# A change to a kernel

A Trainium2 kernel in raw Bass. Each change is traced through the code before it is run; then its result is given, and at the end why.

## The inputs

The reference program's inputs, by name, type and shape:

~~~text
x: float32 [8, 512, 512]
ctx_1024: float32 [8, 512, 512]
mask_BxS2_ik1: int32 [8, 512]
g_xattn: float32 [1]
g_ffn: float32 [1]
L0_xattn_Wq: float32 [512, 512]
L0_xattn_Wk: float32 [512, 512]
L0_xattn_Wv: float32 [512, 512]
L0_ffn_weight: float32 [512, 512]
L0_ffn_gate_w: float32 [8, 512]
L0_ffn_lora_U: float32 [8, 16, 512]
L0_ffn_lora_V: float32 [8, 512, 16]
~~~

## The kernel

This version passes the check below. Lines that stand in the diff are not repeated here, as marked.

~~~python
from contextlib import ExitStack
import concourse.bass as bass
from concourse import mybir
F32 = mybir.dt.float32
F32R = mybir.dt.float32r
I32 = mybir.dt.int32
ALU = mybir.AluOpType
ACT = mybir.ActivationFunctionType
AX = mybir.AxisListType
P = 128
MASK_FILL = -99999.0
LN_EPS = 1e-5
DMA = 16
def flamingo_block(nc, x, ctx_t, mask, g_xattn, g_ffn, wq, wk, wv_t, ffn_t, lora_v, out):
    B, S, D = x.shape
    E, G = 8, 16
    ER = E * G
    C = D // P
    NT = S // P
    N_FFN = D + ER + E
    HALF = D // 2
    TILES = B * NT
    assert S == D == 512 and ER == P and ffn_t.shape[1] == N_FFN and lora_v.shape[0] == ER
    with ExitStack() as stack:
        def sb(name, shape, dt=F32):
            return stack.enter_context(nc.sbuf_tensor(name, shape, dt))
        def psum(name, shape):
            return stack.enter_context(nc.psum_tensor(name, shape, F32))
        def sem(name):
            return stack.enter_context(nc.semaphore(name))
        a_hl = sb("a_hl", [P, 2, C, D], F32R)
        wv_hl = sb("wv_hl", [P, 2, C, D], F32R)
        ffn_hl = sb("ffn_hl", [P, 2, C, N_FFN], F32R)
        lora_v_hl = sb("lora_v_hl", [P, 2, D], F32R)
        xn_t_hl = sb("xn_t_hl", [P, 2, C, S], F32R)
        q_t_hl = sb("q_t_hl", [P, 2, C, S], F32R)
        ctx_t_hl = sb("ctx_t_hl", [P, 2, C, S], F32R)
        v_hl = sb("v_hl", [P, 2, NT, D], F32R)
        p_t_hl = sb("p_t_hl", [P, 2, NT, P], F32R)
        x2_t_hl = sb("x2_t_hl", [P, 2, C, P], F32R)
        tg_t_hl = sb("tg_t_hl", [P, 2, P], F32R)
        wq_hl, wk_hl = v_hl, q_t_hl
        x_in = sb("x_in", [P, NT, D])
        x_res = sb("x_res", [P, NT, D])
        xn = sb("xn", [P, NT, D])
        ctx_raw = sb("ctx_raw", [P, C, S])
        mask_raw = sb("mask_raw", [P, S], I32)
        keep = sb("keep", [P, S])
        fill = sb("fill", [P, S])
        prob = sb("prob", [P, 2, S])
        x2 = sb("x2", [P, NT, D])
        x2n = sb("x2n", [P, 2, D])
        out_sb = sb("out_sb", [P, 2, D])
        stage = sb("stage", [P, C * D])
        stage_ffn = sb("stage_ffn", [P, C * (N_FFN - D) + D])
        wq_raw, wk_raw = x2, x_res
        ident = sb("ident", [P, P])
        minus_half = sb("minus_half", [P, 1])
        gains = sb("gains", [P, 2])
        tanh_g = sb("tanh_g", [P, 2])
        ln1_stats = sb("ln1_stats", [P, NT, 6])
        ln1_mv = sb("ln1_mv", [P, NT, 2])
        ln1_ve = sb("ln1_ve", [P, NT])
        ln1_rstd = sb("ln1_rstd", [P, NT])
        ln2_stats = sb("ln2_stats", [P, 6])
        ln2_mv = sb("ln2_mv", [P, 2, 2])
        ln2_ve = sb("ln2_ve", [P, 2])
        ln2_rstd = sb("ln2_rstd", [P, 2])
        neg_max = sb("neg_max", [P, 2])
        p_sum = sb("p_sum", [P, 2])
        p_inv = sb("p_inv", [P, 2])
        p_scale = sb("p_scale", [P, 2])
        gate_neg_max = sb("gate_neg_max", [P, 2])
        gate_exp = sb("gate_exp", [P, 2, E])
        gate_sum = sb("gate_sum", [P, 2])
        gate_inv = sb("gate_inv", [P, 2])
        tg = sb("tg", [P, 2, P])
        ps_score = psum("ps_score", [P, S])
# ... lines 79 to 91 stand in the diff
        q_mm, q_hi, q_lo = sem("q_mm"), sem("q_hi"), sem("q_lo")
        xn_t_mm, xn_t_hi, xn_t_lo = sem("xn_t_mm"), sem("xn_t_hi"), sem("xn_t_lo")
        ln1_stat, ln1_aggr, xn_ready = sem("ln1_stat"), sem("ln1_aggr"), sem("xn_ready")
        x_kept = sem("x_kept")
        ln1_var, ln1_pow = sem("ln1_var"), sem("ln1_pow")
        ctx_hi, ctx_lo, mask_ready = sem("ctx_hi"), sem("ctx_lo"), sem("mask_ready")
        score_mm, score_masked, score_max, exp_done = sem("score_mm"), sem("score_masked"), sem("score_max"), sem("exp_done")
        p_t_mm, p_t_hi, p_t_lo = sem("p_t_mm"), sem("p_t_hi"), sem("p_t_lo")
        p_inverted, p_scaled = sem("p_inverted"), sem("p_scaled")
        ctx_mm, x2_ready = sem("ctx_mm"), sem("x2_ready")
        ln2_stat, ln2_aggr, ln2_var, ln2_pow, x2n_ready = (
            sem("ln2_stat"), sem("ln2_aggr"), sem("ln2_var"), sem("ln2_pow"), sem("x2n_ready"))
        x2_t_mm, x2_t_hi, x2_t_lo = sem("x2_t_mm"), sem("x2_t_hi"), sem("x2_t_lo")
        ffn_mm, gate_max, gate_exped, gate_inverted, tg_ready = (
            sem("ffn_mm"), sem("gate_max"), sem("gate_exped"), sem("gate_inverted"), sem("tg_ready"))
        tg_t_mm, tg_t_hi, tg_t_lo = sem("tg_t_mm"), sem("tg_t_hi"), sem("tg_t_lo")
        lora_mm, out_ready = sem("lora_mm"), sem("out_ready")
        def tile(b, i, back=0):
            b, i = b + (i - back) // NT, (i - back) % NT
            if isinstance(b, int) and not 0 <= b < B:
                return None
# ... lines 113 to 120 stand in the diff
            engine.wait_ge(semaphore, value)
            engine.sem_inc(waits_passed, 1)
        block = stack.enter_context(nc.Block())
        @block.sync
        def _(sp):
            def load_x(b, j):
                sp.dma_start(x_in[:, j, :], x[b, j * P:(j + 1) * P, :]).then_inc(x_loaded[j], DMA)
            def load_ctx(b):
                sp.dma_start(ctx_raw[:, :, :], ctx_t[b].rearrange("(c p) k -> p c k", p=P)).then_inc(ctx_loaded, DMA)
            def load_mask(b):
                sp.dma_start(mask_raw[:, :], mask.rearrange("(b o) s -> b o s", o=1)[b].broadcast_to([P, S])).then_inc(mask_loaded, DMA)
            def step(b, i):
                last = tile(b, i, 3)
                if last is not None:
                    sp.wait_ge(out_ready, count(*last))
                    lb, li = last
                    sp.dma_start(out[lb, li * P:(li + 1) * P, :], out_sb[:, li % 2, :]).then_inc(stored[li % 2], DMA)
                if i == 0 and tile(b, 0, -NT) is not None:
                    sp.wait_ge(ctx_lo, b + 1)
                    load_ctx(b + 1)
                    sp.wait_ge(mask_ready, 2 * (b + 1))
                    load_mask(b + 1)
                    for j in range(NT):
# ... lines 144 to 154 stand in the diff
            sp.dma_start(gains[:, 1:2], g_ffn.rearrange("(a n) -> a n", a=1).broadcast_to([P, 1])).then_inc(gain_in, DMA)
# ... lines 156 to 162 stand in the diff
                step(0, i)
            with sp.Fori(1, B - 1) as b:
                for i in range(NT):
                    step(b, i)
            for i in range(NT + 3):
                step(B - 1, i)
            for s in range(2):
                sp.wait_ge(stored[s], DMA * TILES // 2)
        @block.gpsimd
        def _(pool):
            def keep_x(b, j):
                if isinstance(b, int) and b == 0:
                    pool.wait_ge(x_loaded[j], DMA)
                else:
                    pool.wait_ge(x_loaded[j], (b + 1) * DMA)
                    wait_apart(pool, x2_ready, count(b - 1, j))
                nc.gpsimd.tensor_copy(x_res[:, j, :], x_in[:, j, :]).then_inc(x_kept, 1)
            def ln1_power(b):
# ... lines 181 to 186 stand in the diff
                    pool.wait_ge(ln2_var, count(*t1))
                    nc.gpsimd.tensor_tensor(ln2_rstd[:, k:k + 1], ln2_ve[:, k:k + 1], minus_half[:, :], ALU.pow).then_inc(ln2_pow, 1)
# ... lines 189 to 196 stand in the diff
            nc.gpsimd.affine_select(out=ident[:, :], in_=ident[:, :], compare_op=ALU.not_equal, fill=1.0,
# ... lines 198 to 204 stand in the diff
                step(0, i)
            with pool.Fori(1, B - 1) as b:
                for i in range(NT):
                    step(b, i)
            for i in range(NT + 3):
                step(B - 1, i)
        @block.tensor
        def _(pe):
            def product(bank, lhs, rhs, cols, lhs_cols, k_chunks=C):
                for c in range(k_chunks):
                    for l, r in ((0, 0), (0, 1), (1, 0)):
                        mm = pe.matmul(bank, lhs[:, l, c, lhs_cols], rhs[:, r, c, cols],
                                       start=(c == 0 and l == r), stop=(c == k_chunks - 1 and l == 1))
                return mm
            def transposes(bank, tiles):
                for c, ap in enumerate(tiles):
                    mm = pe.transpose(bank[:, c * P:(c + 1) * P], ap, ident[:, :])
# ... lines 222 to 239 stand in the diff
                        pe.wait_ge(ctx_lo, b + 1)
                    if t1 is not None:
                        pe.wait_ge(score_masked, count(*t1))
# ... lines 243 to 256 stand in the diff
                        pe.wait_ge(v_lo, count(t1[0], NT - 1))
# ... lines 258 to 263 stand in the diff
                    for l, r in ((0, 0), (0, 1), (1, 0)):
                        for h in range(2):
                            mm = pe.matmul(bank[:, h, 0:HALF], tg_t_hl[:, l, :], lora_v_hl[:, r, h * HALF:(h + 1) * HALF],
                                           start=False, stop=(l == 1), skip_group_check=True)
                    mm.then_inc(lora_mm, 1)
# ... lines 269 to 335 stand in the diff
                step(0, i)
            with pe.Fori(1, B - 1) as b:
                for i in range(NT):
                    step(b, i)
            for i in range(NT + 3):
                step(B - 1, i)
        @block.scalar
        def _(act):
            def hi(ready, value, dst, src, done):
                act.wait_ge(ready, value)
# ... lines 346 to 399 stand in the diff
                for i in range(NT):
                    step(b, i)
            for i in range(NT + 3):
                step(B - 1, i)
        @block.vector
        def _(dve):
            def lo(ready, value, dst, src, high, done):
                dve.wait_ge(ready, value)
                nc.vector.tensor_tensor(dst, src, f32(high), ALU.subtract).then_inc(done, 1)
            def make_mask(b):
                dve.wait_ge(mask_loaded, (b + 1) * DMA)
                nc.vector.tensor_scalar(keep[:, :], mask_raw[:, :], 0, None, ALU.not_equal).then_inc(mask_ready, 1)
                nc.vector.tensor_scalar(fill[:, :], mask_raw[:, :], 0, MASK_FILL, ALU.is_equal, ALU.mult).then_inc(mask_ready, 1)
            def ln1_statistics(b, j):
                dve.wait_ge(x_loaded[j], (b + 1) * DMA)
                nc.vector.bn_stats(ln1_stats[:, j, :], x_in[:, j, :]).then_inc(ln1_stat, 1)
                wait_apart(dve, ln1_stat, count(b, j))
                nc.vector.bn_aggr(ln1_mv[:, j, :], ln1_stats[:, j, :]).then_inc(ln1_aggr, 1)
# ... lines 418 to 437 stand in the diff
                    dve.wait_ge(score_mm, count(*t0))
                    if i == 0:
                        dve.wait_ge(mask_ready, 2 * (b + 1))
                    nc.vector.tensor_tensor(prob[:, k, :], ps_score[:, :], keep[:, :], ALU.mult).then_inc(score_masked, 1)
                    wait_apart(dve, score_masked, count(*t0))
# ... lines 443 to 452 stand in the diff
                    dve.wait_ge(exp_done, count(*t1))
                    nc.vector.reciprocal(p_inv[:, k:k + 1], p_sum[:, k:k + 1]).then_inc(p_inverted, 1)
                    if isinstance(b1, int) and t1 == (0, 0):
                        dve.wait_ge(tanh_ready, 1)
                    dve.wait_ge(p_inverted, count(*t1))
                    nc.vector.tensor_scalar(p_scale[:, k:k + 1], p_inv[:, k:k + 1], tanh_g[:, 0:1], None, ALU.mult).then_inc(p_scaled, 1)
                    dve.wait_ge(x_kept, count(*t1))
                    dve.wait_ge(p_scaled, count(*t1))
                    dve.wait_ge(ctx_mm, count(*t1))
                    nc.vector.scalar_tensor_tensor(x2[:, i1, :], ps_ctx[:, :], p_scale[:, k:k + 1], x_res[:, i1, :],
                                                   ALU.mult, ALU.add).then_inc(x2_ready, 1)
                    dve.wait_ge(x2_ready, count(*t1))
                    nc.vector.bn_stats(ln2_stats[:, :], x2[:, i1, :]).then_inc(ln2_stat, 1)
                    wait_apart(dve, ln2_stat, count(*t1))
                    nc.vector.bn_aggr(ln2_mv[:, k, :], ln2_stats[:, :]).then_inc(ln2_aggr, 1)
                    dve.wait_ge(ln2_aggr, count(*t1))
                    nc.vector.tensor_scalar(ln2_ve[:, k:k + 1], ln2_mv[:, k, 1:2], LN_EPS, None, ALU.add).then_inc(ln2_var, 1)
                if t3 is not None:
                    b3, i3 = t3
                    dve.wait_ge(lora_mm, count(*t3))
                    before = tile(b, i, 5)
                    if before is not None:
                        dve.wait_ge(stored[i3 % 2], DMA * (before[0] * (NT // 2) + (before[1] // 2 + 1)))
                    nc.vector.scalar_tensor_tensor(out_sb[:, i3 % 2, :].rearrange("p (h n) -> p h n", h=2),
                                                   ps_ffn[i3 % 2][:, :, 0:HALF], tanh_g[:, 1:2],
                                                   x2[:, i3, :].rearrange("p (h n) -> p h n", h=2),
                                                   ALU.mult, ALU.add).then_inc(out_ready, 1)
                if t1 is not None:
                    k = t1[1] % 2
# ... lines 482 to 487 stand in the diff
                    dve.wait_ge(ffn_mm, count(*t2))
                    nc.vector.tensor_reduce(gate_neg_max[:, k:k + 1], ps_ffn[k][:, 1, n0:n0 + E], AX.X, ALU.max, negate=True).then_inc(gate_max, 1)
                    dve.wait_ge(gate_exped, count(*t2))
                    nc.vector.reciprocal(gate_inv[:, k:k + 1], gate_sum[:, k:k + 1]).then_inc(gate_inverted, 1)
                    dve.wait_ge(gate_inverted, count(*t2))
                    nc.vector.scalar_tensor_tensor(tg[:, k, :].rearrange("p (e r) -> p e r", e=E),
                                                   ps_ffn[k][:, 1, HALF:HALF + ER].rearrange("p (e r) -> p e r", e=E),
# ... lines 495 to 541 stand in the diff
                for i in range(NT):
                    step(b, i)
            for i in range(NT + 3):
                step(B - 1, i)
def kernel(x, ctx_1024, mask_BxS2_ik1, g_xattn, g_ffn, L0_xattn_Wq, L0_xattn_Wk, L0_xattn_Wv,
           L0_ffn_weight, L0_ffn_gate_w, L0_ffn_lora_U, L0_ffn_lora_V):
    import numpy as np
    import concourse.bacc as bacc
    from concourse.bass_utils import run_bass_kernel_spmd
    arr = lambda a: np.ascontiguousarray(np.asarray(a))
    E, R, D = L0_ffn_lora_U.shape
    arrays = {
        "x": arr(x),
        "ctx_t": arr(np.asarray(ctx_1024).transpose(0, 2, 1)),
        "mask": arr(mask_BxS2_ik1),
        "g_xattn": arr(g_xattn),
        "g_ffn": arr(g_ffn),
        "wq": arr(L0_xattn_Wq),
        "wk": arr(L0_xattn_Wk),
        "wv_t": arr(np.asarray(L0_xattn_Wv).T),
        "ffn_t": arr(np.concatenate([np.asarray(L0_ffn_weight), np.asarray(L0_ffn_lora_U).reshape(E * R, D),
                                     np.asarray(L0_ffn_gate_w)]).T),
        "lora_v": arr(np.asarray(L0_ffn_lora_V).transpose(0, 2, 1).reshape(E * R, -1)),
    }
    nc = bacc.Bacc("TRN2", target_bir_lowering=False, num_devices=1)
    args = [nc.dram_tensor(f"in_{n}", a.shape, mybir.dt.from_np(a.dtype), kind="ExternalInput").ap() for n, a in arrays.items()]
    out = nc.dram_tensor("out", arrays["x"].shape, F32, kind="ExternalOutput").ap()
    flamingo_block(nc, *args, out)
    r = run_bass_kernel_spmd(nc, [{f"in_{n}": a for n, a in arrays.items()}], core_ids=[0])
    return r.results[0]["out"]
~~~

## The check

Each version is built for the chip and then run in the instruction-level simulator with its race detector on. The run must end, and the outputs must be finite and agree with the reference within bounds. A version can fail by a data race, a semaphore race, a deadlock, NaN or inf, wrong values, a read of memory that it has not written, or a refusal by the build. The simulator fills memory that was never written with NaN and refuses most reads of bytes that still belong to an earlier tile.

## Change 1, to the kernel above

~~~diff
--- before.py
+++ after.py
@@ -79,13 +79,15 @@
         ps_ctx = psum("ps_ctx", [P, D])
         ps_work = [psum("ps_work0", [P, 512]), psum("ps_work1", [P, 512])]
         ps_ffn = [psum("ps_ffn0", [P, 2, 512]), psum("ps_ffn1", [P, 2, 512])]
-        wq_in, wk_in, wv_in, ffn_in, lora_in, gain_in = map(sem, ("wq_in", "wk_in", "wv_in", "ffn_in", "lora_in", "gain_in"))
+        wqk_in = [sem(f"wqk_in{c}") for c in range(C)]
+        wv_in, ffn_in, lora_in, gain_in = map(sem, ("wv_in", "ffn_in", "lora_in", "gain_in"))
         x_loaded = [sem(f"x_loaded{j}") for j in range(NT)]
         ctx_loaded, mask_loaded = sem("ctx_loaded"), sem("mask_loaded")
         stored = [sem("stored0"), sem("stored1")]
         waits_passed = sem("waits_passed")
         ident_zeroed, consts_ready = sem("ident_zeroed"), sem("consts_ready")
         tanh_ready = sem("tanh_ready")
+        wqk_hi, wqk_lo = sem("wqk_hi"), sem("wqk_lo")
         weight_hi, weight_lo = sem("weight_hi"), sem("weight_lo")
         a_mm, a_hi, a_lo = sem("a_mm"), sem("a_hi"), sem("a_lo")
         v_mm, v_hi, v_lo = sem("v_mm"), sem("v_hi"), sem("v_lo")
@@ -113,8 +115,24 @@
             return b, i
         def count(b, i):
             return b * NT + (i + 1)
-        def halves(ap):
-            return ap[:, 0], ap[:, 1]
+        WORK = (0, 1, 1, 0)
+        XN_WORK = (0, 0, 1, 1)
+        def p_t_bank(step):
+            return ps_work[WORK[step % NT]]
+        def x2_t_bank(step):
+            return ps_work[1 - WORK[step % NT]]
+        def v_bank(k):
+            return ps_work[(k + 1) % 2]
+        def q_bank(c):
+            return ps_work[c % 2]
+        def xn_t_bank(b, j):
+            if isinstance(b, int) and b == 0:
+                return (ps_score[:, :], ps_ctx[:, :], ps_ffn[0][:, 0, :], ps_ffn[0][:, 1, :])[j]
+            return ps_work[XN_WORK[j]][:, :]
+        def a_bank(m):
+            return ps_ffn[m // 2][:, m % 2, :]
+        def values_of(b):
+            return (2, 3) if isinstance(b, int) and b == 0 else (0, 1, 2, 3)
         def f32(ap):
             return ap.bitcast(F32)
         def wait_apart(engine, semaphore, value):
@@ -144,11 +162,12 @@
                         sp.wait_ge(x_kept, count(b, j))
                         sp.wait_ge(xn_ready, count(b, j))
                         load_x(b + 1, j)
-            sp.dma_start(wk_raw[:, :, :], wk.rearrange("(c p) n -> p c n", p=P)).then_inc(wk_in, DMA)
-            sp.dma_start(wq_raw[:, :, :], wq.rearrange("(c p) n -> p c n", p=P)).then_inc(wq_in, DMA)
+            for c in range(C):
+                for raw, w in ((wk_raw, wk), (wq_raw, wq)):
+                    sp.dma_start(raw[:, c, :], w[c * P:(c + 1) * P, :]).then_inc(wqk_in[c], DMA)
+            load_ctx(0)
             for j in range(NT):
                 load_x(0, j)
-            load_ctx(0)
             load_mask(0)
             sp.dma_start(stage[:, :].rearrange("p (c n) -> p c n", c=C), wv_t.rearrange("(c p) n -> p c n", p=P)).then_inc(wv_in, DMA)
             sp.dma_start(gains[:, 0:1], g_xattn.rearrange("(a n) -> a n", a=1).broadcast_to([P, 1])).then_inc(gain_in, DMA)
@@ -156,7 +175,7 @@
             sp.dma_start(stage_ffn[:, 0:C * (N_FFN - D)].rearrange("p (c n) -> p c n", c=C),
                          ffn_t[:, D:].rearrange("(c p) n -> p c n", p=P)).then_inc(lora_in, DMA)
             sp.dma_start(stage_ffn[:, C * (N_FFN - D):], lora_v).then_inc(lora_in, DMA)
-            sp.wait_ge(weight_lo, 3)
+            sp.wait_ge(weight_lo, 1)
             sp.dma_start(stage[:, :].rearrange("p (c n) -> p c n", c=C),
                          ffn_t[:, 0:D].rearrange("(c p) n -> p c n", p=P)).then_inc(ffn_in, DMA)
             for i in range(NT):
@@ -181,6 +200,8 @@
                 pool.wait_ge(ln1_var, b + 1)
                 nc.gpsimd.tensor_tensor(ln1_rstd[:, :], ln1_ve[:, :], minus_half[:, :].broadcast_to([P, NT]), ALU.pow).then_inc(ln1_pow, 1)
             def step(b, i):
+                if i == 1 and tile(b, 0, -NT) is not None:
+                    ln1_power(b + 1)
                 t1 = tile(b, i, 1)
                 if t1 is not None:
                     k = t1[1] % 2
@@ -189,8 +210,6 @@
                 kept = tile(b, i, -(NT - 1))
                 if kept is not None and not (isinstance(b, int) and b == 0 and i == 0):
                     keep_x(*kept)
-                if i == 1 and tile(b, 0, -NT) is not None:
-                    ln1_power(b + 1)
             nc.gpsimd.memset(ident[:, :], 0.0).then_inc(ident_zeroed, 1)
             nc.gpsimd.memset(minus_half[:, :], -0.5).then_inc(consts_ready, 1)
             pool.wait_ge(ident_zeroed, 1)
@@ -198,7 +217,7 @@
                                     base=0, pattern=[[-1, P]], channel_multiplier=1).then_inc(consts_ready, 1)
             pool.wait_ge(consts_ready, 2)
             ln1_power(0)
-            pool.wait_ge(weight_lo, 1)
+            pool.wait_ge(wqk_lo, 2 * C)
             for j in range(NT):
                 keep_x(0, j)
             for i in range(NT):
@@ -222,18 +241,24 @@
                 return mm
             def step(b, i):
                 t0, t1, t2, t3 = (tile(b, i, d) for d in range(4))
+                more = tile(b, 0, -NT) is not None
+                if i == 0:
+                    before = (q_lo, count(b, 2)), (q_lo, count(b, 3))
+                elif i == 1:
+                    before = (v_lo, count(b, 2)), (v_lo, count(b, 3))
+                elif more:
+                    before = (((tg_t_lo, tile(b, i, 4)), (xn_t_lo, (b + 1, 0))) if i == 2 else
+                              ((xn_t_lo, (b + 1, 1)), (xn_t_lo, (b + 1, 2))))
+                    before = [(s, count(*t)) for s, t in before if t is not None]
+                    before = (before[0], before[-1])
+                else:
+                    before = (tg_t_lo, count(*tile(b, i, 4))), (x2_t_lo, count(*tile(b, i, 3)))
+                    if i == 5:
+                        before = before[::-1]
                 if t1 is not None:
-                    before = tile(b, i, 4)
-                    if i == 0:
-                        pe.wait_ge(q_lo, count(b, NT - 1))
-                    elif i == 1:
-                        pe.wait_ge(v_lo, count(b, NT - 1))
-                    elif i == 3 and tile(b, 0, -NT) is not None:
-                        pe.wait_ge(xn_t_lo, count(b + 1, NT - 1))
-                    elif before is not None:
-                        pe.wait_ge(tg_t_lo, count(*before))
+                    pe.wait_ge(*before[0])
                     pe.wait_ge(exp_done, count(*t1))
-                    transposes(ps_work[0], [prob[:, t1[1] % 2, k * P:(k + 1) * P] for k in range(NT)]).then_inc(p_t_mm, 1)
+                    transposes(p_t_bank(i), [prob[:, t1[1] % 2, k * P:(k + 1) * P] for k in range(NT)]).then_inc(p_t_mm, 1)
                 if t0 is not None:
                     if i == 0:
                         pe.wait_ge(q_lo, count(b, NT - 1))
@@ -243,14 +268,15 @@
                     product(ps_score[:, :], q_t_hl, ctx_t_hl, slice(0, S), slice(i * P, (i + 1) * P)).then_inc(score_mm, 1)
                 if t2 is not None:
                     k = t2[1] % 2
+                    pe.wait_ge(*before[1])
                     pe.wait_ge(x2n_ready, count(*t2))
-                    transposes(ps_work[1], [x2n[:, k, c * P:(c + 1) * P] for c in range(C)]).then_inc(x2_t_mm, 1)
+                    transposes(x2_t_bank(i), [x2n[:, k, c * P:(c + 1) * P] for c in range(C)]).then_inc(x2_t_mm, 1)
                 if t3 is not None:
                     k = t3[1] % 2
                     if t1 is not None:
                         pe.wait_ge(p_t_lo, count(*t1))
                     pe.wait_ge(tg_ready, count(*t3))
-                    transposes(ps_work[0], [tg[:, k, :]]).then_inc(tg_t_mm, 1)
+                    transposes(p_t_bank(i), [tg[:, k, :]]).then_inc(tg_t_mm, 1)
                 if t1 is not None:
                     pe.wait_ge(p_t_lo, count(*t1))
                     if t1[1] == 0:
@@ -258,6 +284,10 @@
                     if t2 is not None:
                         pe.wait_ge(x2_ready, count(*t2))
                     product(ps_ctx[:, :], p_t_hl, v_hl, slice(0, D), slice(0, P)).then_inc(ctx_mm, 1)
+                if i in (2, 3) and more:
+                    if t2 is not None:
+                        pe.wait_ge(x2_t_lo, count(*t2))
+                    xn_transposed(b + 1, (None, None, 1, 3)[i])
                 if t3 is not None:
                     pe.wait_ge(tg_t_lo, count(*t3))
                     bank = ps_ffn[t3[1] % 2]
@@ -269,67 +299,68 @@
                 if t2 is not None:
                     pe.wait_ge(x2_t_lo, count(*t2))
                     if isinstance(t2[0], int) and t2 == (0, 0):
-                        pe.wait_ge(weight_lo, 6)
+                        pe.wait_ge(weight_lo, 4)
                     t4 = tile(b, i, 4)
                     if t4 is not None:
                         pe.wait_ge(out_ready, count(*t4))
-                    bank = ps_ffn[t2[1] % 2]
-                    for c in range(C):
-                        for l, r in ((0, 0), (0, 1), (1, 0)):
-                            ends = dict(start=(c == 0 and l == r), stop=(c == C - 1 and l == 1))
-                            pe.matmul(bank[:, 0, 0:HALF], x2_t_hl[:, l, c, :], ffn_hl[:, r, c, 0:HALF], **ends)
-                            mm = pe.matmul(bank[:, 1, 0:N_FFN - HALF], x2_t_hl[:, l, c, :], ffn_hl[:, r, c, HALF:], **ends)
-                    mm.then_inc(ffn_mm, 1)
+                    for h, cols in ((1, slice(HALF, N_FFN)), (0, slice(0, HALF))):
+                        bank = ps_ffn[t2[1] % 2][:, h, 0:cols.stop - cols.start]
+                        mm = product(bank, x2_t_hl, ffn_hl, cols, slice(0, P))
+                        if h == 1:
+                            mm.then_inc(ffn_mm, 1)
                 if i == 0:
-                    values(b)
-                if i == 2 and tile(b, 0, -NT) is not None:
-                    for j in range(NT):
-                        if j < 2:
-                            if (t2, t3)[j] is not None:
-                                pe.wait_ge((x2_t_lo, tg_t_lo)[j], count(*(t2, t3)[j]))
-                        else:
-                            pe.wait_ge(xn_t_lo, count(b + 1, j - 2))
-                        xn_transposed(b + 1, j)
-                if i == 3 and tile(b, 0, -NT) is not None:
+                    for k in values_of(b):
+                        if k >= 2:
+                            pe.wait_ge(v_lo, count(b, k - 2))
+                        elif (t2, t3)[k] is not None:
+                            pe.wait_ge((x2_t_lo, tg_t_lo)[k], count(*(t2, t3)[k]))
+                        values(k)
+                if i == 1 and more:
+                    if t2 is not None:
+                        pe.wait_ge(x2_t_lo, count(*t2))
+                    xn_transposed(b + 1, 0)
+                if i == 2 and more:
+                    if t3 is not None:
+                        pe.wait_ge(tg_t_lo, count(*t3))
+                    xn_transposed(b + 1, 2)
+                if i == 3 and more:
+                    if t3 is not None:
+                        pe.wait_ge(tg_t_lo, count(*t3))
                     pe.wait_ge(xn_t_lo, count(b + 1, NT - 1))
                     for c in range(C):
-                        if c < 2:
-                            if (t2, t3)[c] is not None:
-                                pe.wait_ge((x2_t_lo, tg_t_lo)[c], count(*(t2, t3)[c]))
-                        else:
+                        if c >= 2:
                             pe.wait_ge(q_lo, count(b + 1, c - 2))
                         queries(c)
             def xn_transposed(b, j):
                 pe.wait_ge(xn_ready, count(b, j))
-                transposes(ps_work[(j + 1) % 2], [xn[:, j, c * P:(c + 1) * P] for c in range(C)]).then_inc(xn_t_mm, 1)
+                transposes(xn_t_bank(b, j), [xn[:, j, c * P:(c + 1) * P] for c in range(C)]).then_inc(xn_t_mm, 1)
             def queries(c):
-                product(ps_work[(c + 1) % 2][:, :], a_hl, xn_t_hl, slice(0, S), slice(c * P, (c + 1) * P)).then_inc(q_mm, 1)
-            def values(b):
-                t2, t3 = tile(b, 0, 2), tile(b, 0, 3)
-                if isinstance(b, int) and b == 0:
-                    pe.wait_ge(weight_lo, 3)
-                for k in range(NT):
-                    if k < 2:
-                        if (t2, t3)[k] is not None:
-                            pe.wait_ge((x2_t_lo, tg_t_lo)[k], count(*(t2, t3)[k]))
-                    else:
-                        pe.wait_ge(v_lo, count(b, k - 2))
-                    product(ps_work[(k + 1) % 2][:, :], ctx_t_hl, wv_hl, slice(0, D), slice(k * P, (k + 1) * P)).then_inc(v_mm, 1)
-            pe.wait_ge(weight_lo, 2)
+                product(q_bank(c)[:, :], a_hl, xn_t_hl, slice(0, S), slice(c * P, (c + 1) * P)).then_inc(q_mm, 1)
+            def values(k):
+                product(v_bank(k)[:, :], ctx_t_hl, wv_hl, slice(0, D), slice(k * P, (k + 1) * P)).then_inc(v_mm, 1)
             for c in range(C):
-                if c >= 2:
-                    pe.wait_ge(a_lo, c - 1)
-                product(ps_work[(c + 1) % 2][:, :], wq_hl, wk_hl, slice(0, D), slice(c * P, (c + 1) * P)).then_inc(a_mm, 1)
+                pe.wait_ge(wqk_lo, 2 * (c + 1))
+                for m in range(C):
+                    for l, r in ((0, 0), (0, 1), (1, 0)):
+                        mm = pe.matmul(a_bank(m), wq_hl[:, l, c, m * P:(m + 1) * P], wk_hl[:, r, c, :],
+                                       start=(c == 0 and l == r), stop=(c == C - 1 and l == 1))
+                    if c == C - 1:
+                        mm.then_inc(a_mm, 1)
+            pe.wait_ge(ctx_lo, 1)
+            pe.wait_ge(weight_lo, 1)
+            values(0)
             pe.wait_ge(consts_ready, 2)
             for j in range(NT):
-                if j < 2:
-                    pe.wait_ge(a_lo, j + 3)
-                else:
-                    pe.wait_ge(xn_t_lo, j - 1)
+                if j >= 2:
+                    pe.wait_ge(a_lo, j - 1)
                 xn_transposed(0, j)
+            values(1)
+            pe.wait_ge(a_lo, C)
             pe.wait_ge(xn_t_lo, NT)
             for c in range(C):
-                if c >= 2:
+                if c < 2:
+                    pe.wait_ge(v_lo, 2 - c)
+                else:
                     pe.wait_ge(q_lo, c - 1)
                 queries(c)
             for i in range(NT):
@@ -346,54 +377,61 @@
                 nc.scalar.activation(dst, src, ACT.Copy).then_inc(done, 1)
             def step(b, i):
                 t0, t1, t2, t3 = (tile(b, i, d) for d in range(4))
+                more = tile(b, 0, -NT) is not None
                 if t1 is not None:
-                    hi(p_t_mm, count(*t1), p_t_hl[:, 0], ps_work[0][:, :], p_t_hi)
+                    hi(p_t_mm, count(*t1), p_t_hl[:, 0], p_t_bank(i)[:, :], p_t_hi)
                 if t2 is not None:
-                    hi(x2_t_mm, count(*t2), x2_t_hl[:, 0], ps_work[1][:, :], x2_t_hi)
+                    hi(x2_t_mm, count(*t2), x2_t_hl[:, 0], x2_t_bank(i)[:, :], x2_t_hi)
                 if t3 is not None:
-                    hi(tg_t_mm, count(*t3), tg_t_hl[:, 0], ps_work[0][:, 0:P], tg_t_hi)
+                    hi(tg_t_mm, count(*t3), tg_t_hl[:, 0], p_t_bank(i)[:, 0:P], tg_t_hi)
                 if t0 is not None:
                     k = i % 2
                     act.wait_ge(score_max, count(*t0))
                     nc.scalar.activation(prob[:, k, :], prob[:, k, :], ACT.Exp, bias=neg_max[:, k:k + 1], scale=-1.0,
                                          accum_out=p_sum[:, k:k + 1]).then_inc(exp_done, 1)
-                if i == 3 and tile(b, 0, -NT) is not None:
+                if i == 3 and more:
                     act.wait_ge(score_mm, count(b, i))
                     hi(ctx_loaded, (b + 2) * DMA, ctx_t_hl[:, 0], ctx_raw[:, :, :], ctx_hi)
+                if i in (2, 3) and more:
+                    xn_t_high(b + 1, (None, None, 1, 3)[i])
                 if t2 is not None:
                     k = t2[1] % 2
                     act.wait_ge(gate_max, count(*t2))
                     nc.scalar.activation(gate_exp[:, k, :], ps_ffn[k][:, 1, N_FFN - HALF - E:N_FFN - HALF], ACT.Exp,
                                          bias=gate_neg_max[:, k:k + 1], accum_out=gate_sum[:, k:k + 1]).then_inc(gate_exped, 1)
                 if i == 0:
-                    for k in range(NT):
-                        hi(v_mm, count(b, k), v_hl[:, 0, k, :], ps_work[(k + 1) % 2][:, :], v_hi)
-                if i == 2 and tile(b, 0, -NT) is not None:
-                    for j in range(NT):
-                        xn_t_high(b + 1, j)
-                if i == 3 and tile(b, 0, -NT) is not None:
+                    for k in values_of(b):
+                        v_high(b, k)
+                if i in (1, 2) and more:
+                    xn_t_high(b + 1, (None, 0, 2)[i])
+                if i == 3 and more:
                     for c in range(C):
                         q_high(b + 1, c)
+            def v_high(b, k):
+                hi(v_mm, count(b, k), v_hl[:, 0, k, :], v_bank(k)[:, :], v_hi)
             def xn_t_high(b, j):
                 hi(xn_t_mm, count(b, j), xn_t_hl[:, 0, :, j * P:(j + 1) * P],
-                   ps_work[(j + 1) % 2][:, :].rearrange("p (c n) -> p c n", c=C), xn_t_hi)
+                   xn_t_bank(b, j).rearrange("p (c n) -> p c n", c=C), xn_t_hi)
             def q_high(b, c):
-                hi(q_mm, count(b, c), q_t_hl[:, 0, c, :], ps_work[(c + 1) % 2][:, :], q_hi)
-            hi(wk_in, DMA, wk_hl[:, 0], wk_raw[:, :, :], weight_hi)
-            hi(wq_in, DMA, wq_hl[:, 0], wq_raw[:, :, :], weight_hi)
+                hi(q_mm, count(b, c), q_t_hl[:, 0, c, :], q_bank(c)[:, :], q_hi)
             for c in range(C):
-                hi(a_mm, c + 1, a_hl[:, 0, c, :], ps_work[(c + 1) % 2][:, :], a_hi)
+                hi(wqk_in[c], 2 * DMA, wk_hl[:, 0, c, :], wk_raw[:, c, :], wqk_hi)
+                nc.scalar.activation(wq_hl[:, 0, c, :], wq_raw[:, c, :], ACT.Copy).then_inc(wqk_hi, 1)
+            hi(ctx_loaded, DMA, ctx_t_hl[:, 0], ctx_raw[:, :, :], ctx_hi)
+            act.wait_ge(gain_in, 2 * DMA)
+            nc.scalar.activation(tanh_g[:, :], gains[:, :], ACT.Tanh).then_inc(tanh_ready, 1)
+            hi(wv_in, DMA, wv_hl[:, 0], stage[:, :].rearrange("p (c n) -> p c n", c=C), weight_hi)
+            for m in range(C):
+                hi(a_mm, m + 1, a_hl[:, 0, m, :], a_bank(m), a_hi)
+            v_high(0, 0)
             for j in range(NT):
                 xn_t_high(0, j)
-            hi(ctx_loaded, DMA, ctx_t_hl[:, 0], ctx_raw[:, :, :], ctx_hi)
-            hi(wv_in, DMA, wv_hl[:, 0], stage[:, :].rearrange("p (c n) -> p c n", c=C), weight_hi)
-            for c in range(C):
-                q_high(0, c)
-            act.wait_ge(gain_in, 2 * DMA)
-            nc.scalar.activation(tanh_g[:, :], gains[:, :], ACT.Tanh).then_inc(tanh_ready, 1)
+            v_high(0, 1)
             hi(lora_in, 2 * DMA, ffn_hl[:, 0, :, D:], stage_ffn[:, 0:C * (N_FFN - D)].rearrange("p (c n) -> p c n", c=C), weight_hi)
             nc.scalar.activation(lora_v_hl[:, 0], stage_ffn[:, C * (N_FFN - D):], ACT.Copy, scale=1.0 / G).then_inc(weight_hi, 1)
             hi(ffn_in, DMA, ffn_hl[:, 0, :, 0:D], stage[:, :].rearrange("p (c n) -> p c n", c=C), weight_hi)
+            for c in range(C):
+                q_high(0, c)
             for i in range(NT):
                 step(0, i)
             with act.Fori(1, B - 1) as b:
@@ -418,20 +456,20 @@
             def ln1_variance(b):
                 dve.wait_ge(ln1_aggr, count(b, NT - 1))
                 nc.vector.tensor_scalar(ln1_ve[:, :], ln1_mv[:, :, 1], LN_EPS, None, ALU.add).then_inc(ln1_var, 1)
-            def ln1_normalise(b):
+            def ln1_normalise(b, tiles):
                 dve.wait_ge(ln1_pow, b + 1)
-                for j in range(NT):
+                for j in tiles:
                     nc.vector.tensor_scalar(xn[:, j, :], x_in[:, j, :], ln1_mv[:, j, 0:1], ln1_rstd[:, j:j + 1],
                                             ALU.subtract, ALU.mult).then_inc(xn_ready, 1)
             def xn_t_low(b, j):
                 lo(xn_t_hi, count(b, j), xn_t_hl[:, 1, :, j * P:(j + 1) * P],
-                   ps_work[(j + 1) % 2][:, :].rearrange("p (c n) -> p c n", c=C), xn_t_hl[:, 0, :, j * P:(j + 1) * P], xn_t_lo)
+                   xn_t_bank(b, j).rearrange("p (c n) -> p c n", c=C), xn_t_hl[:, 0, :, j * P:(j + 1) * P], xn_t_lo)
             def q_low(b, c):
-                lo(q_hi, count(b, c), q_t_hl[:, 1, c, :], ps_work[(c + 1) % 2][:, :], q_t_hl[:, 0, c, :], q_lo)
+                lo(q_hi, count(b, c), q_t_hl[:, 1, c, :], q_bank(c)[:, :], q_t_hl[:, 0, c, :], q_lo)
             def step(b, i):
                 t0, t1, t2, t3 = (tile(b, i, d) for d in range(4))
                 if t1 is not None:
-                    lo(p_t_hi, count(*t1), p_t_hl[:, 1].rearrange("p k n -> p (k n)"), ps_work[0][:, :],
+                    lo(p_t_hi, count(*t1), p_t_hl[:, 1].rearrange("p k n -> p (k n)"), p_t_bank(i)[:, :],
                        p_t_hl[:, 0].rearrange("p k n -> p (k n)"), p_t_lo)
                 if t0 is not None:
                     k = i % 2
@@ -443,10 +481,13 @@
                     nc.vector.tensor_tensor_reduce(prob[:, k, :], prob[:, k, :], fill[:, :], -1.0, 3.0e38, ALU.add, ALU.min,
                                                    neg_max[:, k:k + 1]).then_inc(score_max, 1)
                 if t2 is not None:
-                    lo(x2_t_hi, count(*t2), x2_t_hl[:, 1].rearrange("p k n -> p (k n)"), ps_work[1][:, :],
+                    lo(x2_t_hi, count(*t2), x2_t_hl[:, 1].rearrange("p k n -> p (k n)"), x2_t_bank(i)[:, :],
                        x2_t_hl[:, 0].rearrange("p k n -> p (k n)"), x2_t_lo)
                 if t3 is not None:
-                    lo(tg_t_hi, count(*t3), tg_t_hl[:, 1], ps_work[0][:, 0:P], tg_t_hl[:, 0], tg_t_lo)
+                    lo(tg_t_hi, count(*t3), tg_t_hl[:, 1], p_t_bank(i)[:, 0:P], tg_t_hl[:, 0], tg_t_lo)
+                more = tile(b, 0, -NT) is not None
+                if i == 1 and more:
+                    ln1_normalise(b + 1, (0, 1))
                 if t1 is not None:
                     b1, i1 = t1
                     k = i1 % 2
@@ -482,6 +523,8 @@
                     dve.wait_ge(ln2_pow, count(*t1))
                     nc.vector.tensor_scalar(x2n[:, k, :], x2[:, t1[1], :], ln2_mv[:, k, 0:1], ln2_rstd[:, k:k + 1],
                                             ALU.subtract, ALU.mult).then_inc(x2n_ready, 1)
+                if i in (2, 3) and more:
+                    xn_t_low(b + 1, (None, None, 1, 3)[i])
                 if t2 is not None:
                     k = t2[1] % 2
                     n0 = N_FFN - HALF - E
@@ -495,47 +538,48 @@
                                                    gate_inv[:, k:k + 1],
                                                    gate_exp[:, k, :].rearrange("p (e r) -> p e r", r=1).broadcast_to([P, E, G]),
                                                    ALU.mult, ALU.mult).then_inc(tg_ready, 1)
-                more = tile(b, 0, -NT) is not None
                 if i == 0:
-                    for k in range(NT):
-                        lo(v_hi, count(b, k), v_hl[:, 1, k, :], ps_work[(k + 1) % 2][:, :], v_hl[:, 0, k, :], v_lo)
-                if i == 0 and more:
-                    ln1_statistics(b + 1, 0)
-                    ln1_statistics(b + 1, 1)
+                    for k in values_of(b):
+                        v_low(b, k)
+                    if more:
+                        for j in range(NT):
+                            ln1_statistics(b + 1, j)
+                        ln1_variance(b + 1)
                 if i == 1 and more:
-                    ln1_statistics(b + 1, 2)
-                    ln1_statistics(b + 1, 3)
-                    ln1_variance(b + 1)
-                    ln1_normalise(b + 1)
-                if i == 2 and more:
-                    for j in range(NT):
-                        xn_t_low(b + 1, j)
+                    ln1_normalise(b + 1, (2, 3))
+                if i in (1, 2) and more:
+                    xn_t_low(b + 1, (None, 0, 2)[i])
                 if i == 3 and more:
                     make_mask(b + 1)
                     lo(ctx_hi, b + 2, ctx_t_hl[:, 1], ctx_raw[:, :, :], ctx_t_hl[:, 0], ctx_lo)
                     for c in range(C):
                         q_low(b + 1, c)
+            def v_low(b, k):
+                lo(v_hi, count(b, k), v_hl[:, 1, k, :], v_bank(k)[:, :], v_hl[:, 0, k, :], v_lo)
+            for c in range(C):
+                lo(wqk_hi, 2 * c + 1, wk_hl[:, 1, c, :], wk_raw[:, c, :], wk_hl[:, 0, c, :], wqk_lo)
+                lo(wqk_hi, 2 * c + 2, wq_hl[:, 1, c, :], wq_raw[:, c, :], wq_hl[:, 0, c, :], wqk_lo)
+            lo(ctx_hi, 1, ctx_t_hl[:, 1], ctx_raw[:, :, :], ctx_t_hl[:, 0], ctx_lo)
             for j in range(NT):
                 ln1_statistics(0, j)
             ln1_variance(0)
-            ln1_normalise(0)
-            lo(weight_hi, 1, wk_hl[:, 1], wk_raw[:, :, :], wk_hl[:, 0], weight_lo)
-            lo(weight_hi, 2, wq_hl[:, 1], wq_raw[:, :, :], wq_hl[:, 0], weight_lo)
-            for c in range(C):
-                lo(a_hi, c + 1, a_hl[:, 1, c, :], ps_work[(c + 1) % 2][:, :], a_hl[:, 0, c, :], a_lo)
+            make_mask(0)
+            lo(weight_hi, 1, wv_hl[:, 1], stage[:, :].rearrange("p (c n) -> p c n", c=C), wv_hl[:, 0], weight_lo)
+            ln1_normalise(0, range(NT))
+            for m in range(C):
+                lo(a_hi, m + 1, a_hl[:, 1, m, :], a_bank(m), a_hl[:, 0, m, :], a_lo)
+            v_low(0, 0)
             for j in range(NT):
                 xn_t_low(0, j)
-            make_mask(0)
-            lo(ctx_hi, 1, ctx_t_hl[:, 1], ctx_raw[:, :, :], ctx_t_hl[:, 0], ctx_lo)
-            lo(weight_hi, 3, wv_hl[:, 1], stage[:, :].rearrange("p (c n) -> p c n", c=C), wv_hl[:, 0], weight_lo)
+            v_low(0, 1)
+            lo(weight_hi, 2, ffn_hl[:, 1, :, D:], stage_ffn[:, 0:C * (N_FFN - D)].rearrange("p (c n) -> p c n", c=C),
+               ffn_hl[:, 0, :, D:], weight_lo)
+            dve.wait_ge(weight_hi, 3)
+            nc.vector.scalar_tensor_tensor(lora_v_hl[:, 1], stage_ffn[:, C * (N_FFN - D):], 1.0 / G, f32(lora_v_hl[:, 0]),
+                                           ALU.mult, ALU.subtract).then_inc(weight_lo, 1)
+            lo(weight_hi, 4, ffn_hl[:, 1, :, 0:D], stage[:, :].rearrange("p (c n) -> p c n", c=C), ffn_hl[:, 0, :, 0:D], weight_lo)
             for c in range(C):
                 q_low(0, c)
-            lo(weight_hi, 4, ffn_hl[:, 1, :, D:], stage_ffn[:, 0:C * (N_FFN - D)].rearrange("p (c n) -> p c n", c=C),
-               ffn_hl[:, 0, :, D:], weight_lo)
-            dve.wait_ge(weight_hi, 5)
-            nc.vector.scalar_tensor_tensor(lora_v_hl[:, 1], stage_ffn[:, C * (N_FFN - D):], 1.0 / G, f32(lora_v_hl[:, 0]),
-                                           ALU.mult, ALU.subtract).then_inc(weight_lo, 1)
-            lo(weight_hi, 6, ffn_hl[:, 1, :, 0:D], stage[:, :].rearrange("p (c n) -> p c n", c=C), ffn_hl[:, 0, :, 0:D], weight_lo)
             for i in range(NT):
                 step(0, i)
             with dve.Fori(1, B - 1) as b:
~~~

### Trace

1. Inventory, in diff order.
- Semaphores: `wq_in`, `wk_in` go; `wqk_in[c]`, `wqk_hi`, `wqk_lo` come.
- Helpers: `halves` goes. `WORK=(0,1,1,0)`, `XN_WORK=(0,0,1,1)`, `p_t_bank`, `x2_t_bank`, `v_bank`, `q_bank`, `xn_t_bank`, `a_bank`, `values_of` come.
- SP: weights load in chunks, ctx goes before x, and the stage reload waits for `weight_lo` 1.
- Pool: `ln1_power(b+1)` goes first in step 1; `keep_x(0,j)` waits for `wqk_lo` 8.
- PE: new `before` waits, xn transposes spread over steps 1 to 3, FFN half 1 issued first, A accumulated over four banks, `values(0)` and `values(1)` in the prologue.
- ACT and DVE: matching order. DVE takes all statistics at step 0 and normalises in two pairs at step 1.

2. Weight chunks. Both DMAs of chunk c add to `wqk_in[c]`. ACT waits for `2 * DMA`, the full total, so no partial mix meets the wait. ACT raises `wqk_hi` to 2c+1 and 2c+2, DVE waits for exactly those, and PE waits for `wqk_lo, 2 * (c + 1)`. The slices are [P,512] on both sides. The aliases are `wk_raw=x_res`, `wq_raw=x2`, `wk_hl=q_t_hl`, `wq_hl=v_hl`. Can `keep_x(0,0)` overwrite an unread `wk_raw`? Pool waits for `wqk_lo` 8, which follows every ACT and DVE read. The first x2 write comes after `ctx_mm`, later still.

3. A product. For c=0..3 and m=0..3, `start` is true once per bank, at c=0 and l=r=0. The four groups are open together, but in `ps_ffn[0]` halves 0 and 1 and `ps_ffn[1]` halves 0 and 1, which are four separate 2 KiB banks. The Trainium skill's page on PSUM makes the clearing of written-bits per bank and quadrant, so no group clears another. ACT reads bank m after `a_mm` m+1, set on that bank's last matmul, while PE has moved to other banks.

4. Prologue PE against the aliases. `values(0)` writes `ps_work[1]` after `ctx_lo` 1 and `weight_lo` 1. `v_high(0,0)` then overwrites `v_hl` chunk 0, which is `wq_hl`. Are the A matmuls done with it? It waits for `v_mm` 1, behind them on PE, and the TensorE page says matmuls complete in program order. Transposes j=0,1 go to `ps_score` and `ps_ctx`; j=2 waits for `a_lo` 1 (a_bank(0)) and j=3 for `a_lo` 2 (a_bank(1)). `values(1)` uses `ps_work[0]`. Query 0 uses `ps_work[0]` and waits for `v_lo` 2; query 1 uses `ps_work[1]` and waits for `v_lo` 1; queries 2 and 3 wait for `q_lo` 1 and 2. `q_high(0,c)` overwrites `wk_hl` only after `q_mm`, behind A. `a_lo` 4 and `xn_t_lo` 4 precede the queries.

5. Prologue deadlock. ACT order: wqk, ctx, tanh, wv, A, v0, xn 0 to 3, v1, lora, lora_v, ffn, q. The gain and lora loads are issued before SP's `weight_lo` 1 wait. DVE reaches wv low before `ln1_normalise`; Pool's `ln1_power(0)` needs only `ln1_var` and the constants. The ffn stage DMA needs `weight_lo` 1, met long before ACT waits for `ffn_in`. `weight_hi` values 1,2,3,4 are wv, lora columns, lora_v, ffn, and DVE uses that order. PE's 4 is the full set. No cycle appears.

6. Bank ledger for step(b,0), b≥1. p_t takes bank 0, last held by query 2: `q_lo, count(b, 2)`. x2_t takes bank 1, query 3: `q_lo, count(b, 3)`. tg takes bank 0 after `p_t_lo`. Values 0 to 3 use 1,0,1,0 after `x2_t_lo`, `tg_t_lo`, `v_lo` and `v_lo`. At b=0 only k=2,3 run; did query 3 leave bank 1? The score code waits for `q_lo, count(b, NT - 1)` first, so it did. The `v_mm` counts continue at 3 and 4.

7. Step(b,1). p_t takes bank 1 after value 2's `v_lo` and x2_t takes bank 0 after value 3's. xn 0 takes bank 0 after `x2_t_lo(t2)`. At b=0, t2 is None and that wait vanishes. Is value 3 still unread? t1=(0,0), so the ctx branch has already waited for `v_lo, count(t1[0], NT - 1)`, which is 4. That closes it.

8. Step(b,2). p_t takes bank 1 after step 1's tg; at b=0 there was no tg, and p_t_lo was awaited in step 1. x2_t takes bank 0 after `xn_t_lo(b+1,0)`. xn 1 takes bank 0 after `x2_t_lo(t2)`; xn 2 takes bank 1 after `tg_t_lo(t3)`, or after p_t_lo at b=0.
Step(b,3): p_t in bank 0 after xn 1, x2_t in bank 1 after xn 2, xn 3 in bank 1 after `x2_t_lo`. Queries start after `tg_t_lo` and the last `xn_t_lo`.

9. Last batch, i=3. `before[0]` is `tg_t_lo` of tile(b,3,4), yet p_t takes bank 0, which x2_t used in step 2; only i=5 is reversed. Is this the missing wait? PE in step 2 already ran `pe.wait_ge(x2_t_lo, count(*t2))` ahead of the FFN, and the lora branch waited for `tg_t_lo`. Both banks are therefore free at the end of this step 2, whatever `before` names. At i=4,5,6 the same waits hold, and tile(b,6,3) and tile(b,6,4) exist, so `count` gets no None.

10. FFN split. `ffn_mm` now fires after half 1, while half 0 is still being written. The gate reads `ps_ffn[k][:, 1, ...]`, a different bank from half 0. `out_ready` waits for `lora_mm`, behind half 0 on PE. The lora matmuls write half 1 only after `tg_ready`, and `start=False` keeps the sums. Reuse waits for `out_ready(t4)`. Column widths are 392 and 256, both within a bank. `x2_t_hl` is rewritten only after the next `x2_t_mm`, behind half 0.

11. Statistics at step 0: a cycle? DVE waits for `x_loaded[3]` of b+1; SP waits for `x_kept(b,3)`; Pool's `keep_x(b,3)` waits for `x2_ready(b-1,3)`, which DVE produced earlier in that same step. SP's preceding `out_ready(b-1,1)` is earlier too. For step 1, DVE normalises before t1 and needs `ln1_pow`; Pool now runs `ln1_power` before its `ln2_var` wait, so the order agrees. Had it stayed behind, there would have been a cycle. `ln1_aggr` is awaited in `ln1_variance` before ln1_mv is used.

12. ACT and DVE order in steps 2 and 3. PE issues xn 1 (3) before lora and FFN; ACT takes it before gate exp; DVE takes its low after out and x2n and before the gate. PE's lora needs only `tg_t_lo`, already given, so DVE's `lora_mm` wait is met. xn counts run 0,1,2,3 on all three engines. ctx high at step 3 waits for `score_mm`, and the values that read `ctx_t_hl` were at step 0.

13. Weighing. No fault was found. `halves` is removed and no printed line uses it. SBUF is unchanged, PSUM stays at eight banks, and semaphores grow by four. The riskiest new access is xn 0 of batch 1 into `ps_work[0]` at step(0,1), closed by the `v_lo` 4 wait in the ctx branch. The forecast is a pass.

Verdict before the run: it passes the check (chance of passing: 89 in 100).

### Result

The version passed the check.

## Why change 1 passed

A near version deadlocked:

~~~text
DeadlockException: Deadlock detected!
simulate(): machine quiescent with 30 timeline(s) still parked — deadlock:
  core 0 I-1755: parked on SemWait { wait: SyncWait { sync_type: semaphore, id: 133, ant_name: Some("xn_t_mm"), wait_mode: sem_ge_imm, wait_value: Some(5), wait_reg: None }, receive_overhead_ns: 8 }
  core 0 I-2091: parked on SemWait { wait: SyncWait { sync_type: semaphore, id: 141, ant_name: Some("ln1_pow"), wait_mode: sem_ge_imm, wait_value: Some(2), wait_reg: None }, receive_overhead_ns: 7 }
[cut]
~~~

From that version to this one:

~~~diff
--- before.py
+++ after.py
@@ -201,4 +201,6 @@
                 nc.gpsimd.tensor_tensor(ln1_rstd[:, :], ln1_ve[:, :], minus_half[:, :].broadcast_to([P, NT]), ALU.pow).then_inc(ln1_pow, 1)
             def step(b, i):
+                if i == 1 and tile(b, 0, -NT) is not None:
+                    ln1_power(b + 1)
                 t1 = tile(b, i, 1)
                 if t1 is not None:
@@ -209,6 +211,4 @@
                 if kept is not None and not (isinstance(b, int) and b == 0 and i == 0):
                     keep_x(*kept)
-                if i == 1 and tile(b, 0, -NT) is not None:
-                    ln1_power(b + 1)
             nc.gpsimd.memset(ident[:, :], 0.0).then_inc(ident_zeroed, 1)
             nc.gpsimd.memset(minus_half[:, :], -0.5).then_inc(consts_ready, 1)
~~~

The easiest place to break was step(0, 1), where DVE now calls `ln1_normalise(b + 1, (0, 1))` before its `t1` branch. That call waits for `ln1_pow` 2. In the same step Pool's `t1` branch waits for `ln2_var` 1, and `keep_x(1, 0)` waits for `x2_ready` 1; DVE makes both increments only in its later `t1` branch. Pool must therefore issue `ln1_power(b + 1)` ahead of those waits. The passing version puts it first in Pool's step, and its own wait, `ln1_var` 2, is met by `ln1_variance(b + 1)`, which DVE ran at step(0, 0).

The near version leaves `ln1_power(b + 1)` last. Pool then waits for `ln2_var`, DVE waits for `ln1_pow`, and neither can go on. The message prints the wait on `ln1_pow` 2, which is DVE's. It also prints `xn_t_mm` 5, which is likely ACT's `xn_t_high(1, 0)`: PE cannot transpose without `xn_ready` 5. Pool's own wait is not in the printed part and follows from the code.

The deciding rule comes from the code: waits on one engine's stream block what stands behind them, so two streams must meet their crossed waits in a compatible order.

On a chip. No chip run of this version is shown, and a pass in the simulator leaves that open.

The trace in hindsight. The forecast was right. Step 11 decided it: "Pool now runs `ln1_power` before its `ln2_var` wait", with the cycle that the old place would give, which is the near version's deadlock. The counts rechecked include the banks 1, 0, 1, 0 for the values, widths 392 and 256, four added semaphores and eight PSUM banks. For the removed `halves`, the completed run settles step 13 for the lines it built. The bank orders of steps 6 to 9 are closed by printed waits, and the run agrees in the simulator only.

To carry over. When a consumer's wait is moved ahead of other work on its engine, check that the producing engine issues the matching increment before any wait on that same work.
